# A change to a kernel

A Trainium2 kernel in raw Bass. Each change is traced through the code before it is run; then its result is given, and at the end why.

## The inputs

The reference program's inputs, by name, type and shape:

~~~text
L0_attn_a_x: float32 [8, 512, 128]
L0_attn_a_Wq: float32 [128, 128]
L0_attn_a_bq: float32 [128]
L0_attn_a_Wk: float32 [128, 128]
L0_attn_a_bk: float32 [128]
L0_attn_a_Wv: float32 [128, 128]
L0_attn_a_bv: float32 [128]
L0_attn_a_Wo: float32 [128, 128]
L0_attn_a_bo: float32 [128]
L0_attn_a_alpha: float32 [16, 5]
L0_attn_a_phi: float32 [16, 5]
L0_attn_a_temperature: float32 [1]
L0_attn_a_gamma: float32 [128]
L0_attn_a_beta: float32 [128]
L0_attn_b_Wq: float32 [128, 128]
L0_attn_b_bq: float32 [128]
L0_attn_b_Wk: float32 [128, 128]
L0_attn_b_bk: float32 [128]
L0_attn_b_Wv: float32 [128, 128]
L0_attn_b_bv: float32 [128]
L0_attn_b_dist_emb: float32 [511, 8]
L0_ffn_W_router: float32 [128, 8]
L0_ffn_W_up: float32 [8, 128, 512]
L0_ffn_W_down: float32 [8, 512, 128]
L0_ffn_W_sh_up: float32 [128, 512]
L0_ffn_W_sh_down: float32 [512, 128]
~~~

## The kernel

This version passes the check below. Parts that the changes do not touch are left out, as marked.

~~~python
from contextlib import ExitStack
import numpy as np
import concourse.bass as bass
from concourse import mybir
F32 = mybir.dt.float32
BF16 = mybir.dt.bfloat16
I32 = mybir.dt.int32
U32 = mybir.dt.uint32
ALU = mybir.AluOpType
ACT = mybir.ActivationFunctionType
AX = mybir.AxisListType
P = 128
B, L, D = 8, 512, 128
H, HD = 16, 8
QT = L // P
NT = B * QT
HG = 4
# ... lines 18 to 20 left out
FREQS = (31.0, 37.0, 41.0, 43.0, 47.0)
# ... lines 22 to 24 left out
E, HID = 8, 512
# ... lines 26 to 28 left out
MAX_POS = 256
FAR = 120.0
ACT_LAST = (0,)
LEFT = "hhmhlm"
RIGHT = "hmhlhm"
NR = len(LEFT) * HD
ODD = 64
FRAC = 24
# ... lines 37 to 39 left out
def build(nc, a):
    ctx = ExitStack()
    with ctx:
# ... lines 43 to 52 left out
        def sb(c, name, shape, dt=F32):
            return c.enter_context(nc.sbuf_tensor(name, shape, dt))
# ... lines 55 to 57 left out
        def sem(c, name):
            held.append(nc.alloc_semaphore(name=name))
            return held[-1]
# ... lines 61 to 65 left out
        ident = sb(ctx, "ident", [P, P])
        mv = sb(ctx, "mv", [P, NT, 2])
        rstd = sb(ctx, "rstd", [P, NT])
        with ExitStack() as c:
# ... lines 70 to 72 left out
            with ExitStack() as c2:
                X = sb(c2, "X", [P, NT, D])
                project_block(nc, sb, ps, sem, "a", a, X, V, ident, mv, rstd, dram, params, bound)
            wave_attention(nc, sb, ps, sem, a, V, ident, dram, params, bound)
        X = sb(ctx, "X2", [P, NT, D])
# ... lines 78 to 83 left out
        layer_norm(nc, sb, sem, "lnf2", X, mv, rstd)
        experts(nc, sb, ps, sem, "f2", a, X, ident, mv, rstd, dram)
        last_block(nc, sem, a, X)
def last_block(nc, sem, a, X):
    with ExitStack() as c:
# ... lines 89 to 91 left out
        def _(sp):
            sp.dma_start(a["out"].rearrange("b (t p) d -> p (b t) d", p=P), X[:]).then_inc(stored, 16)
            sp.wait_ge(stored, 16)
def layer_norm(nc, sb, sem, name, src, mv, rstd):
    with ExitStack() as c:
# ... lines 97 to 105 left out
        step = sem(c, name + "_step")
        block = c.enter_context(nc.Block())
        @block.vector
        def _(dve):
            for t in range(NT):
                dve.bn_stats(stats[:, t, :], src[:, t, :]).then_inc(stat, 1)
# ... lines 112 to 115 left out
            dve.tensor_scalar(var[:], mv[:, :, 1], 1e-5, None, ALU.add).then_inc(var_ready, 1)
# ... lines 117 to 124 left out
            dve.tensor_scalar(t2[:], t2[:], 1.5, None, ALU.add).then_inc(step, 1)
# ... lines 126 to 131 left out
def project_block(nc, sb, ps, sem, layer, a, X, V, ident, mv, rstd, dram, params, bound):
# ... lines 133 to 135 left out
    NS = len(sides)
    SPLIT = (0, 2 * QT, NT)
    with ExitStack() as c:
# ... lines 139 to 155 left out
        part = {(s, w): sb(c, f"{layer}_part{s}{w}", [P, 2, L], BF16) for s in range(NS) for w in "hml"}
# ... lines 157 to 200 left out
        t_loaded = sem(c, layer + "_t_loaded")
# ... lines 202 to 205 left out
        each = 16 * len(LEFT)
        @block.sync
        def _(sp):
            x = a["x"].rearrange("b (t p) d -> b p t d", p=P)
            def load_x(b):
                sp.dma_start(X[:, b * QT:(b + 1) * QT, :], x[b]).then_inc(x_loaded[b], 16)
            def send(b):
                u = b % 2
                for s, (_, dst, order) in enumerate(sides):
                    for r, w in enumerate(order):
# ... lines 216 to 221 left out
                        if wave:
                            sp.dma_start(
                                dram[dst][b * H:(b + 1) * H, r * HD:(r + 1) * HD, :],
                                part[s, w][:, u, :]).then_inc(stored[s][u], 16)
                        else:
                            sp.dma_start(
                                dram[dst][r * HD:(r + 1) * HD, :, b * H:(b + 1) * H, :]
                                .rearrange("d t h n -> h d t n"),
                                part[s, w][:, u, :].rearrange("p (t n) -> p t n", t=QT)).then_inc(stored[s][u], 16)
# ... lines 231 to 234 left out
            if wave:
                load_x(0)
                load_x(1)
                sp.dma_start(temp[:, 0:1], a["temperature"].to_broadcast((P, 1))).then_inc(small, 16)
                sp.dma_start(raw[:, 0, :], a["phi"].to_broadcast((P, H * NF))).then_inc(small, 16)
                sp.dma_start(raw[:, 1, :], a["alpha"].to_broadcast((P, H * NF))).then_inc(small, 16)
            for t, src in ((wq, "wq"), (wk, "wk"), (wv, "wv")):
                sp.dma_start(t[:], a[layer + "_" + src]).then_inc(small, 16)
            for t, src in ((bq, "bq"), (bk, "bk")):
                sp.dma_start(t[:], a[layer + "_" + src]).then_inc(small, 16)
            sp.dma_start(bv[:], a[layer + "_bv"].to_broadcast((P, D))).then_inc(small, 16)
            if wave:
# ... lines 247 to 249 left out
                sp.dma_start(t_full[:, 0, 0:WIN - 1], a["table_up"]).then_inc(t_loaded, 16)
                sp.dma_start(t_full[:, 1, 0:WIN - 1], a["table_down"]).then_inc(t_loaded, 16)
            for b in range(B):
                send(b)
                if wave and b == B - 2:
                    sp.wait_ge(t_step, 6)
                    for way, order in enumerate((LEFT, RIGHT)):
                        for r, w in enumerate(order):
                            sp.dma_start(dram["t_parts"][r * HD:(r + 1) * HD, way, :],
                                         t_part[w][:, way, :]).then_inc(t_stored, 16)
            for u in range(2):
                if not wave:
                    sp.wait_ge(v_stored[u], 16 * (B // 2))
                for s in range(NS):
                    sp.wait_ge(stored[s][u], each * (B // 2))
# ... lines 265 to 267 left out
        def _(dve):
            def statistics(k):
                lo, hi = SPLIT[k], SPLIT[k + 1]
                some = slice(lo, hi)
                for t in range(lo, hi):
                    if wave and t % QT == 0:
                        dve.wait_ge(x_loaded[t // QT], 16)
                    dve.bn_stats(stats[:, t, :], X[:, t, :]).then_inc(stat, 1)
# ... lines 276 to 279 left out
                dve.tensor_scalar(var[:, some], mv[:, some, 1], 1e-5, None, ALU.add).then_inc(var_ready, 1)
# ... lines 281 to 288 left out
                dve.tensor_scalar(t2[:, some], t2[:, some], 1.5, None, ALU.add).then_inc(norm, 1)
# ... lines 290 to 292 left out
            def normalise(b):
                if b >= 2:
                    dve.wait_ge(xT_ps, b - 1)
                for t in range(b * QT, (b + 1) * QT):
                    dve.tensor_scalar(xn[:, b % 2, t % QT, :], X[:, t, :], mv[:, t, 0:1], rstd[:, t:t + 1],
                                      ALU.subtract, ALU.mult).then_inc(xn_ready, 1)
            def take_values(b):
# ... lines 300 to 303 left out
                for t in range(QT):
                    dve.tensor_tensor(
                        V[:, b * GPB + 1:(b + 1) * GPB + 1, t, :, 0:HD] if wave else Vs[:, u, :, t, :, 0:HD],
                        psV[:, u, t, :].rearrange("p (g h d) -> p g h d", g=GPB, h=HG),
                        bv[:].rearrange("p (g h d) -> p g h d", g=GPB, h=HG), ALU.add).then_inc(v_taken, 1)
            def residues(b):
                u = b % 2
                for s in range(NS):
# ... lines 312 to 315 left out
                    dve.tensor_tensor(rest[s][:, u, :], full[s][:, u, :], part[s, "h"][:, u, :],
                                      ALU.subtract).then_inc(residue, 1)
            def lows(b):
                u = b % 2
                for s in range(NS):
                    dve.wait_ge(mid, b * NS + s + 1)
                    if b >= 2:
                        dve.wait_ge(stored[s][u], each * (b // 2))
                    dve.tensor_tensor(part[s, "l"][:, u, :], rest[s][:, u, :], part[s, "m"][:, u, :],
                                      ALU.subtract).then_inc(low, 1)
# ... lines 326 to 356 left out
            if wave:
                dve.wait_ge(topped, NS * B)
                dve.tensor_reduce(topr[:], top[:], AX.X, ALU.max).then_inc(topped, 1)
                dve.tensor_scalar(raw[:, 0, :], raw[:, 0, :], 1.0 / TWO_PI, None, ALU.mult).then_inc(prep, 1)
                dve.wait_ge(prep, 6)
                dve.tensor_scalar(turns[:], raw[:, 0, :], ROUND, ROUND, ALU.add, ALU.subtract).then_inc(prep, 1)
                dve.wait_ge(prep, 7)
                dve.tensor_tensor(raw[:, 0, :], raw[:, 0, :], turns[:], ALU.subtract).then_inc(prep, 1)
# ... lines 365 to 371 left out
                for f in range(NF):
                    dve.scalar_tensor_tensor(
                        out=later[:].rearrange("p (h f) -> p h f", f=NF)[:, :, f], in0=phases[:, :, 0],
                        scalar=-FREQS[0] / FREQS[f], in1=phases[:, :, f], op0=ALU.mult, op1=ALU.add).then_inc(prep, 1)
                dve.wait_ge(prep, 11 + NF)
                dve.tensor_copy(params[:, :, 2, :], later[:].rearrange("p (g n) -> p g n", g=GPB)).then_inc(prep, 1)
        if wave:
            @block.gpsimd
            def _(pool):
                pool.memset(ident[:], 0.0).then_inc(made, 1)
# ... lines 382 to 385 left out
                pool.wait_ge(t_loaded, 32)
# ... lines 387 to 390 left out
                pool.tensor_tensor(t_rest[:], t_full[:], t_part["h"][:], ALU.subtract).then_inc(t_step, 1)
# ... lines 392 to 394 left out
                pool.tensor_tensor(t_rest[:], t_rest[:], t_part["m"][:], ALU.subtract).then_inc(t_step, 1)
# ... lines 396 to 402 left out
        def _(act):
# ... lines 404 to 412 left out
            def take_side(b, s):
# ... lines 414 to 425 left out
                if b >= 2:
                    act.wait_ge(stored[s][u], each * (b // 2))
                act.copy(part[s, "h"][:, u, :], full[s][:, u, :]).then_inc(high, 1)
            def take_rest(b, s):
                act.wait_ge(residue, b * NS + s + 1)
                act.copy(part[s, "m"][:, b % 2, :], rest[s][:, b % 2, :]).then_inc(mid, 1)
# ... lines 432 to 473 left out
def wave_attention(nc, sb, ps, sem, a, V, ident, dram, params, bound):
    N = QT * L
    HALF = N // 2
    SR, AR = 2, 2 * HG
# ... lines 478 to 481 left out
    with ExitStack() as c:
# ... lines 483 to 520 left out
        def load(sp, g, u):
            for dst, src in ((qp, "qa_parts"), (kp, "ka_parts")):
                sp.dma_start(dst[:, u, :, :], dram[src][bass.ds(g * HG, HG), :, :]
                             .rearrange("h r n -> r h n")).then_inc(qk_loaded[u], 16)
# ... lines 525 to 570 left out
        def _(pe):
# ... lines 572 to 576 left out
            def make_scores(n, u, h, half):
                pe.wait_ge(s_ready, n * 2 + half + C_SREADY)
                for k in range(2):
                    kt = half * 2 + k
# ... lines 581 to 597 left out
            def pair(gg, last):
                for u in range(2):
                    g = gg * 2 + u
                    for h in range(HG):
# ... lines 602 to 609 left out
                        for f in range(PE_F):
                            pe.wait_ge(sine, n * NF + f + 1 + C_SINE)
                            for kt in range(QT):
                                if f == 0 and kt % 2 == 0:
                                    pe.wait_ge(added, n * ADDS - ADDS + kt // 2 + 1 + C_ADDED)
# ... lines 615 to 635 left out
        def _(act):
# ... lines 637 to 664 left out
            def pair(gg, last, general):
                for u in range(2):
                    g = gg * 2 + u
                    for h in range(HG):
                        n = g * HG + h
                        final = last and u == 1 and h == HG - 1
# ... lines 671 to 703 left out
        def _(dve):
            def make_turns(n, u, h, f, general):
                at = wave[:, h % 2, f, :]
                src, scalar, row = first[:, h % SR, :], FREQS[0] / FREQS[f], 2
                if general:
                    per, src, row = 1.0 / FREQS[f], s[:, h % SR, :], 0
                    k = n * (3 * NF) + 3 * f
                    dve.tensor_scalar(at, src, per, ROUND, ALU.mult, ALU.add).then_inc(reduced, 1)
                    dve.wait_ge(reduced, k + 1)
                    dve.tensor_scalar(at, at, ROUND, None, ALU.subtract).then_inc(reduced, 1)
                    dve.wait_ge(reduced, k + 2)
                    dve.scalar_tensor_tensor(out=at, in0=src, scalar=per, in1=at, op0=ALU.mult,
                                             op1=ALU.subtract).then_inc(reduced, 1)
                    dve.wait_ge(reduced, k + 3)
                    src, scalar = at, float(2 ** FRAC)
                dve.tensor_scalar(angle[:, h % 2, f, :], src, scalar, par[:, u, row, h * NF + f:h * NF + f + 1],
                                  ALU.mult, ALU.add).then_inc(turned if f < NF - 1 else last_turned, 1)
            def make_angles(n, u, h, gs, general):
                dve.wait_ge(s_ready, gs + (h + 1) * 2 + C_SREADY)
                per_head = NF - 1 if general else NF - 2
                for f in range(NF + 1):
# ... lines 725 to 732 left out
                    if f:
                        at = angle[:, h % 2, f - 1, :]
                        if f == 1 and not general:
                            at = first[:, h % SR, :]
# ... lines 737 to 742 left out
            def add_sine(n, u, h, f):
                dve.wait_ge(sine, n * NF + f + 1 + C_SINE)
                for half in range(2):
# ... lines 746 to 752 left out
                    dve.scalar_tensor_tensor(
                        out=score[:, u * HG + h, cols], in0=wave[:, h % 2, f, cols],
                        scalar=par[:, u, 1, h * NF + f:h * NF + f + 1], in1=other,
                        op0=ALU.mult, op1=ALU.add).then_inc(added, 1)
            def pair(gg, last, general):
                for u in range(2):
                    g = gg * 2 + u
                    for h in range(HG):
                        n = g * HG + h
                        final = last and u == 1 and h == HG - 1
# ... lines 763 to 785 left out
def wave_output(nc, sb, ps, sem, a, X, ident, mv, rstd, dram):
    with ExitStack() as c:
        Y = sb(c, "Y", [P, NT, D])
        with ExitStack() as c2:
# ... lines 790 to 810 left out
            def _(sp):
# ... lines 812 to 816 left out
                sp.dma_start(bo[:], a["bo"].to_broadcast((P, D))).then_inc(loaded, 16)
                sp.dma_start(X[:], a["x"].rearrange("b (t p) d -> p (b t) d", p=P)).then_inc(loaded, 16)
# ... lines 819 to 852 left out
            def _(dve):
                dve.wait_ge(loaded, 48)
                with dve.Fori(0, B) as b:
                    dve.wait_ge(g_ps, b + 3)
                    dve.tensor_scalar(orec[:, 0, :, :], psG[:, :, :, :, HD].rearrange("p q g h -> p q (g h)"),
                                      1e-10, None, ALU.add).then_inc(o_sum, 1)
# ... lines 859 to 862 left out
                    dve.tensor_tensor(oq[:].rearrange("p q (h d) -> p q h d", h=H),
                                      psG[:, :, :, :, 0:HD].rearrange("p q g h d -> p q (g h) d"),
                                      orec[:, 1, :, :].rearrange("p q (h o) -> p q h o", o=1)
                                      .to_broadcast((P, QT, H, HD)), ALU.mult).then_inc(o_ready, 1)
                    dve.wait_ge(y_ps, b + 1)
                    for qt in range(QT):
                        dve.tensor_tensor(Y[:, bass.ds(b * QT + qt, 1), :].rearrange("p a n -> p (a n)"),
                                          psY[:, qt, :], bo[:], ALU.add).then_inc(y_ready, 1)
        layer_norm(nc, sb, sem, "lny", Y, mv, rstd)
        with ExitStack() as c2:
# ... lines 873 to 879 left out
            def _(sp):
                sp.dma_start(gamma[:], a["gamma"].to_broadcast((P, D))).then_inc(loaded, 16)
                sp.dma_start(beta[:], a["beta"].to_broadcast((P, D))).then_inc(loaded, 16)
                sp.wait_ge(loaded, 32)
            @block.vector
            def _(dve):
                for t in range(NT):
                    dve.tensor_scalar(Y[:, t, :], Y[:, t, :], mv[:, t, 0:1], rstd[:, t:t + 1],
                                      ALU.subtract, ALU.mult).then_inc(step, 1)
# ... lines 889 to 893 left out
                dve.tensor_tensor(X[:], X[:], beta[:].rearrange("p (o d) -> p o d", o=1).to_broadcast(wide),
                                  ALU.add).then_inc(step, 1)
                dve.wait_ge(step, NT + 2)
                dve.tensor_tensor(X[:], X[:], Y[:], ALU.add).then_inc(step, 1)
def experts(nc, sb, ps, sem, name, a, X, ident, mv, rstd, dram):
# ... lines 899 to 903 left out
    R_BANK, K_BANK = 2, 3
# ... lines 905 to 909 left out
    with ExitStack() as c:
# ... lines 911 to 937 left out
        slot = sb(c, name + "_slot", [P, 2, NT], U32)
# ... lines 939 to 959 left out
        psR = pp[:, R_BANK, 0:NT * E].rearrange("p (t e) -> p t e", e=E)
# ... lines 961 to 970 left out
        step = sem(c, name + "_route_step")
# ... lines 972 to 1019 left out
        def _(pool):
# ... lines 1021 to 1050 left out
            for n in range(NSCAT):
# ... lines 1052 to 1054 left out
                pool.indirect_dma_start(
                    out=yg[:, n % RING_Y, :], out_offset=None, in_=y_d,
                    in_offset=bass.IndirectOffsetOnAxis(ap=slot[:, k, t:t + 1], axis=0)
                ).then_inc(gathered[n % RING_Y], 16)
        @block.vector
        def _(dve):
            wide = (P, NT, E)
            def over_experts(t):
                return t.rearrange("p (t o) -> p t o", o=1).to_broadcast(wide)
            def over_tokens(t):
                return t.rearrange("p (o e) -> p o e", o=1).to_broadcast(wide)
            for t in range(NT):
                dve.tensor_scalar(xn[:, t, :], X[:, t, :], mv[:, t, 0:1], rstd[:, t:t + 1],
                                  ALU.subtract, ALU.mult).then_inc(xn_ready, 1)
            dve.wait_ge(made, 10)
            dve.wait_ge(prob_ready, 1)
            dve.tensor_reduce(top[:, 0, :], prob[:], AX.X, ALU.max).then_inc(step, 1)
# ... lines 1072 to 1076 left out
            dve.tensor_reduce(best[:, 0, :], first[:], AX.X, ALU.max).then_inc(step, 1)
# ... lines 1078 to 1080 left out
            dve.scalar_tensor_tensor(out=rest[:], in0=first[:], scalar=-2.0, in1=prob[:],
                                     op0=ALU.mult, op1=ALU.add).then_inc(step, 1)
            dve.wait_ge(step, 6)
            dve.tensor_reduce(top[:, 1, :], rest[:], AX.X, ALU.max).then_inc(step, 1)
# ... lines 1085 to 1089 left out
            dve.tensor_reduce(best[:, 1, :], second[:], AX.X, ALU.max).then_inc(step, 1)
# ... lines 1091 to 1093 left out
            dve.tensor_tensor(mask[:], first[:], second[:], ALU.add).then_inc(mask_ready, 1)
            dve.tensor_tensor(total[:], top[:, 0, :], top[:, 1, :], ALU.add).then_inc(step, 1)
            dve.wait_ge(step, 12)
            dve.tensor_scalar(total[:], total[:], 1e-6, None, ALU.add).then_inc(step, 1)
# ... lines 1098 to 1100 left out
            dve.tensor_tensor(wts[:], top[:], total[:].rearrange("p (o t) -> p o t", o=1).to_broadcast((P, 2, NT)),
# ... lines 1102 to 1104 left out
            for k in range(5):
                dve.wait_ge(step, 16 + k)
                back = 2 ** k
                dve.tensor_tensor(scan[:, (k + 1) % 2, PAD:PAD + NT, :], scan[:, k % 2, PAD:PAD + NT, :],
                                  scan[:, k % 2, PAD - back:PAD + NT - back, :], ALU.add).then_inc(step, 1)
            dve.wait_ge(step, 21)
            dve.tensor_tensor(count[:], scan[:, 1, PAD + NT - 1, :], psK[:, 1, NT - 1, :], ALU.add).then_inc(step, 1)
            dve.tensor_tensor(rest[:], psK[:, 0, :, :], scan[:, 1, PAD:PAD + NT, :], ALU.add).then_inc(ranks_read, 1)
            dve.wait_ge(step, 22)
            dve.tensor_scalar(count[:], count[:], 1.0 / P, 0.498046875, ALU.mult, ALU.add).then_inc(step, 1)
            dve.wait_ge(step, 23)
            dve.tensor_scalar(tiles[:], count[:], ROUND, ROUND, ALU.add, ALU.subtract).then_inc(step, 1)
            dve.wait_ge(step, 24)
            dve.tensor_copy(upto[:, 0, HG:], tiles[:]).then_inc(step, 1)
            for k in range(3):
                dve.wait_ge(step, 25 + k)
                back = 2 ** k
                dve.tensor_tensor(upto[:, (k + 1) % 2, HG:], upto[:, k % 2, HG:],
                                  upto[:, k % 2, HG - back:HG + E - back], ALU.add).then_inc(step, 1)
            dve.wait_ge(step, 28)
            dve.tensor_tensor(base[:], upto[:, 1, HG:], tiles[:], ALU.subtract).then_inc(step, 1)
# ... lines 1126 to 1129 left out
            dve.tensor_tensor(rest[:], rest[:], over_tokens(base[:]), ALU.add).then_inc(step, 1)
# ... lines 1131 to 1134 left out
            dve.tensor_reduce(slotf[:, 0, :], first[:], AX.X, ALU.add).then_inc(step, 1)
            dve.tensor_reduce(slotf[:, 1, :], second[:], AX.X, ALU.add).then_inc(step, 1)
            dve.wait_ge(step, 35)
            dve.tensor_copy(slot[:], slotf[:]).then_inc(slots_ready, 1)
            dve.tensor_scalar(tilef[:], slotf[:], 1.0 / P, 0.498046875, ALU.mult, ALU.subtract).then_inc(step, 1)
            dve.wait_ge(step, 36)
            dve.tensor_scalar(tilef[:], tilef[:], ROUND, ROUND, ALU.add, ALU.subtract).then_inc(step, 1)
            dve.wait_ge(step, 37)
            dve.scalar_tensor_tensor(out=offset[:], in0=tilef[:], scalar=-float(P), in1=slotf[:],
                                     op0=ALU.mult, op1=ALU.add).then_inc(step, 1)
            dve.wait_ge(step, 38)
            def add_shared(b):
                dve.wait_ge(s_down, (b + 1) * HT)
                dve.tensor_tensor(X[:, b * QT:(b + 1) * QT, :], X[:, b * QT:(b + 1) * QT, :],
                                  pp[:, S_BANKS[b % 3], :].rearrange("p (t d) -> p t d", d=D),
                                  ALU.add).then_inc(s_added, 1)
# ... lines 1151 to 1164 left out
            dve.scalar_tensor_tensor(out=token[:], in0=pp[:, I_BANK, 0:TILES], scalar=float(P), in1=low[:],
                                     op0=ALU.mult, op1=ALU.add).then_inc(tokens_ready, 1)
            counts = (P, TILES, E)
            dve.tensor_tensor(past[:], ahead[:].rearrange("p (t o) -> p t o", o=1).to_broadcast(counts),
                              upto[:, 1, HG:].rearrange("p (o e) -> p o e", o=1).to_broadcast(counts),
                              ALU.is_ge).then_inc(step, 1)
            dve.wait_ge(step, 40)
            dve.tensor_reduce(owner[:], past[:], AX.X, ALU.add).then_inc(step, 1)
# ... lines 1173 to 1202 left out
            for n in range(NSCAT):
                t, k = divmod(n, 2)
# ... lines 1205 to 1209 left out
                dve.scalar_tensor_tensor(out=X[:, t, :], in0=yg[:, n % RING_Y, :], scalar=wts[:, k, t:t + 1],
                                         in1=X[:, t, :], op0=ALU.mult, op1=ALU.add).then_inc(combined, 1)
        @block.scalar
        def _(act):
# ... lines 1214 to 1217 left out
            act.activation(prob[:], psR, ACT.Sigmoid).then_inc(prob_ready, 1)
# ... lines 1219 to 1241 left out
        def _(pe):
            pe.wait_ge(wr_loaded, 16)
            for b in range(B + 1):
                if b < B:
                    if b >= 2:
                        pe.wait_ge(t_ready, b - 1)
                    for t in range(QT):
                        pe.wait_ge(xn_ready, b * QT + t + 1)
                        mm = pe.transpose(pp[:, b % 2, t * P:(t + 1) * P], xn[:, b * QT + t, :], ident[:])
                    mm.then_inc(t_ps, 1)
                if b:
                    pe.wait_ge(t_ready, b)
                    for t in range(QT):
                        mm = pe.matmul(psR[:, (b - 1) * QT + t, :], xnT[:, b - 1, t * P:(t + 1) * P], wr[:],
# ... lines 1256 to 1263 left out
            def shared_down(n):
                b, ht = divmod(n, HT)
# ... lines 1266 to 1273 left out
            SUMS = (16, 18, 20, 22)
            def sum_tokens(part):
                each = NT // len(SUMS)
                for t in range(part * each, (part + 1) * each):
# ... lines 1278 to 1283 left out
                if part == len(SUMS) - 1:
# ... lines 1285 to 1287 left out
            for n in range(B * HT):
# ... lines 1289 to 1297 left out
                if n in SUMS:
                    sum_tokens(SUMS.index(n))
            def turn_rows(g):
# ... lines 1301 to 1303 left out
                for t in range(GT):
                    mm = pe.transpose(pp[:, g % 2, t * P:(t + 1) * P], xsS[:, g % 3, t, :], ident[:])
                mm.then_inc(xs_turned, 1)
            def rows_up(i):
                g, t = divmod(i, GT)
# ... lines 1309 to 1320 left out
            def rows_down(i, e):
                g, t = divmod(i, GT)
# ... lines 1323 to 1328 left out
                                   start=(t == 0 and ht == 0), stop=(ht == HT - 1), skip_group_check=True)
                mm.then_inc(down, 1)
            pe.wait_ge(experts_loaded, 32)
            pe.wait_ge(owner_ready, 1)
            pe.wait_ge(ranks_read, 1)
            pe.wait_ge(s_added, B)
            pe.wait_ge(s_relued, B * HT)
            turn_rows(0)
            which = {}
            for i in range(TILES + 2):
                if i < TILES:
                    which[i] = rows_up(i)
                    if i % GT == 1 and i // GT + 1 < NG_T:
                        turn_rows(i // GT + 1)
                if i >= 2:
                    rows_down(i - 2, which[i - 2])
def distance_attention(nc, sb, ps, sem, a, X, ident, dram):
    PAIRS = P // 2
    NB = 2
    BH = NB * H
    NQ = B // NB * QT
    NU = NQ * QT
    ROWS = ODD + NR
    CH = 4
    CP = P // CH
    HB = BH // 4
    NPAIR = BH // 2
    RING = 3
# ... lines 1357 to 1402 stand in the diff
        mx = sb(c, "mx", [P, BH, QT])
        m = sb(c, "m", [P, BH])
        rec = sb(c, "drec", [P, H])
        ctxt = sb(c, "ctxt", [P, H, HD])
        oS = sb(c, "oS", [P, L])
        psR = ps(c, "psR", [P, RING, 2, L])
# ... lines 1409 to 1415 stand in the diff
        qb_ready = sem(c, "qb_ready")
        kb_ready = sem(c, "kb_ready")
        filled = sem(c, "filled")
        act_took = sem(c, "act_took")
        dve_took = sem(c, "dve_took")
        maxed = sem(c, "maxed")
        m_ready = sem(c, "m_ready")
        shifted = sem(c, "shifted")
        pv = sem(c, "pv")
        psO_clear = sem(c, "psO_clear")
        o_taken = sem(c, "o_taken")
        ctx_step = sem(c, "ctx_step")
        block = c.enter_context(nc.Block())
        @block.sync
        def _(sp):
            def load(dst, src, q, t, landed):
                g = q // QT
                for at in (0, ODD):
                    sp.dma_start(dst[at:at + NR, :, :],
                                 dram[src][:, t, g * BH:(g + 1) * BH, :]).then_inc(landed, 16)
            def load_q(q):
                if q >= 2:
# ... lines 1438 to 1446 stand in the diff
                for i in range(NB):
                    sp.dma_start(Vb[:, i, :, :, :, :].rearrange("p g t h d -> p (g t h d)"),
# ... lines 1449 to 1470 stand in the diff
                for odd in range(2):
                    rows = slice(odd * ODD, odd * ODD + NR)
                    pool.tensor_copy(
                        dst[rows, :, odd, :],
                        src[rows, :, :].rearrange("r h (n two) -> r n h two", two=2)[:, :, :, odd]
# ... lines 1476 to 1496 stand in the diff
                if n >= RING:
                    old = fills[n - RING]
                    if old in by_act:
                        pe.wait_ge(act_took, by_act[old])
                    else:
# ... lines 1502 to 1517 stand in the diff
                    pair = k * (CP // 2) + j
                    w = w0 - 2 * pair
                    out = slot[:, j // 8, :].rearrange("p (n h) -> p n h", h=BH)
                    mm = pe.matmul(out[:, 2 * (j % 8):2 * (j % 8) + 2, :], T[:, way, w:w + P],
                                   src[:, pair, :, :], start=(j % 8 == 0), stop=True,
# ... lines 1523 to 1542 stand in the diff
                        mm = pe.matmul(slot[:, i, kt * P:(kt + 1) * P], S[:, 2 * j + i, kt * P:(kt + 1) * P],
                                       ident[:], start=(kt == 0), stop=True, is_transpose=True,
                                       skip_group_check=True)
                mm.then_inc(filled, 1)
            def values(q, j):
                i, g = divmod(j, GPB)
                pe.wait_ge(act_took, by_act["e", q, 2 * j + 1])
                if g == 0:
                    if i == 0:
                        pe.wait_ge(v_loaded, 16 * NB * (q // QT + 1))
                    if q:
                        pe.wait_ge(o_taken, (q - 1) * NB + i + 1)
                for kt in range(QT):
                    for h in range(HG):
                        row, pair = h * (P // HG), q * NPAIR + 2 * j + h // 2
                        mm = pe.matmul(psO[row:row + VW, i, g, :], Vb[:, i, g, kt, h, :],
                                       W[:, pair % RING_W, h % 2, kt * P:(kt + 1) * P],
                                       start=(kt == 0), stop=(kt == QT - 1), skip_group_check=True)
                mm.then_inc(pv, 1)
            def outputs(q, i):
                pe.wait_ge(o_taken, q * NB + i + 1)
                slot = free_slot(fill["o", q, i])
                for g in range(GPB):
                    mm = pe.transpose(slot[:, 0, g * P:(g + 1) * P], oS[:, g * P:(g + 1) * P], ident[:])
                mm.then_inc(filled, 1)
            pe.wait_ge(t_loaded, 32)
            pe.wait_ge(zeroed, 2)
            pe.wait_ge(psO_clear, 1)
            for kind, i, k in plan:
                if kind in ("r1", "r2"):
                    positions(kind, i, k)
                elif kind == "c":
                    content(i, k)
                elif kind == "e":
# ... lines 1577 to 1592 stand in the diff
                n = fill["e", q, j]
                act.wait_ge(filled, n + 1)
                pair = q * NPAIR + j
                if pair >= RING_W:
                    act.wait_ge(pv, (pair - RING_W) // 2 + 1)
                act.activation(W[:, pair % RING_W, :, :].rearrange("p a n -> p (a n)"),
                               psR[:, n % RING, :, :].rearrange("p a n -> p (a n)"),
                               ACT.Exp, scale=1.0 / SHARP).then_inc(act_took, 1)
            def take(q, i):
                if q or i:
                    act.wait_ge(filled, fill["o", q - (i == 0), 1 - i] + 1)
                act.wait_ge(pv, q * NQUAD + (i + 1) * GPB)
                act.copy(oS[:], psO[:, i, :, :].rearrange("p g n -> p (g n)")).then_inc(o_taken, 1)
            for kind, i, k in plan:
                if kind in ("r1", "r2"):
                    keep(kind, i, k)
                elif kind == "e":
                    weigh(i, k)
                elif kind == "pv" and k % GPB == GPB - 1:
                    take(i, k // GPB)
# ... lines 1613 to 1640 stand in the diff
                n = fill["o", q, i]
                out = psR[:, n % RING, 0, :].rearrange("p (h n) -> p h n", n=P // HG)
                dve.wait_ge(filled, n + 1)
                dve.reciprocal(rec[:], out[:, :, HD]).then_inc(ctx_step, 1)
                dve.wait_ge(ctx_step, at + 1)
                dve.tensor_tensor(ctxt[:], out[:, :, 0:HD],
                                  rec[:].rearrange("p (h a) -> p h a", a=1).to_broadcast((P, H, HD)),
                                  ALU.mult).then_inc(dve_took, 1)
# ... lines 1649 to 1670 stand in the diff
          "L0_attn_b_bk", "L0_attn_b_bv", "L0_ffn_W_router"]
def kernel(**inputs):
    import concourse.bacc as _bacc
    from concourse.bass_utils import run_bass_kernel_spmd as _run
    x = {k: np.asarray(v) for k, v in inputs.items()}
    col, row = (P, 1), (1, -1)
    distance = np.arange(-(L - 1), L)
    at = MAX_POS - 1 + distance
    at = np.where(at < 0, at + 2 * MAX_POS - 1, at)
    at = np.minimum(at, 2 * MAX_POS - 2)
    table = x["L0_attn_b_dist_emb"][at].T
    data = {
        "x": x["L0_attn_a_x"],
        "temperature": x["L0_attn_a_temperature"].reshape(1, 1),
        "phi": x["L0_attn_a_phi"].reshape(row),
        "alpha": x["L0_attn_a_alpha"].reshape(row),
        "wo": x["L0_attn_a_Wo"].T,
        "bo": x["L0_attn_a_bo"].reshape(row),
        "gamma": x["L0_attn_a_gamma"].reshape(row),
        "beta": x["L0_attn_a_beta"].reshape(row),
        "w_router": x["L0_ffn_W_router"],
        "w_up": x["L0_ffn_W_up"].transpose(1, 0, 2),
        "w_sh_up": x["L0_ffn_W_sh_up"],
        "w_down": x["L0_ffn_W_down"].reshape(E, HT, P, D).transpose(2, 0, 1, 3),
        "w_sh_down": x["L0_ffn_W_sh_down"].reshape(HT, P, D).transpose(1, 0, 2),
        "table_up": table,
        "table_down": table[:, ::-1],
    }
    for layer in "ab":
        for w in "qkv":
            data[f"{layer}_w{w}"] = x[f"L0_attn_{layer}_W{w}"].T
            data[f"{layer}_b{w}"] = x[f"L0_attn_{layer}_b{w}"].reshape(row if w == "v" else col)
    data = {f"in_{k}": np.ascontiguousarray(v) for k, v in data.items()}
    nc = _bacc.Bacc("TRN2", target_bir_lowering=False, num_devices=1)
    a = {k[3:]: nc.dram_tensor(k, v.shape, mybir.dt.from_np(v.dtype), kind="ExternalInput").ap()
         for k, v in data.items()}
    a["out"] = nc.dram_tensor("out_dram", (B, L, D), F32, kind="ExternalOutput").ap()
# ... lines 1708 to 1710 left out
~~~

## The check

Each version is built for the chip and then run in the instruction-level simulator with its race detector on. The run must end, and the outputs must be finite and agree with the reference within bounds. A version can fail by a data race, a semaphore race, a deadlock, NaN or inf, wrong values, a read of memory that it has not written, or a refusal by the build. The simulator fills memory that was never written with NaN and refuses most reads of bytes that still belong to an earlier tile.

## Change 1, to the kernel above

~~~diff
--- before.py
+++ after.py
@@ -1357,46 +1357,87 @@
     NQUAD = BH // HG
     RING_W = 4
     LAG = 2
-    def unit_steps(u):
-        q, kt = divmod(u, QT)
-        out = []
-        if u < NU:
-            for k in range(CH):
-                out.append(("r1", u, k))
-        if kt == 0 and q:
-            if u < NU:
-                out += [("r2", u, k) for k in range(2)]
-            for j in range(NPAIR):
-                out.append(("e", q - 1, j))
+    KS = QT - 1
+    KB = 2
+    def tile_of(u):
+        q, t = divmod(u, QT)
+        return t if (q % QT + q // QT) % 2 == 0 else QT - 1 - t
+    def with_scores(u, others):
+        out, each = [], len(others) // 4
+        for k in range(4):
+            out.append(("c", u, k))
+            out += others[k * each:(k + 1) * each]
+            if k:
+                out.append(("max", u, k - 1))
+        return out + [("max", u, 3)]
+    def tile_steps(q):
+        u = q * QT
+        last = u + QT - 1
+        out = with_scores(u, [("r2", u + 1, k) for k in range(CH)])
+        for v in (u + 1, u + 2):
+            out += with_scores(v, [(kind, v + 1, k) for kind in ("r1", "r2") for k in range(CH)])
+        after = [u + QT, u + QT + 1] if q + 1 < NQ else []
+        early = [("r1", after[0], k) for k in range(CH)] if after else []
+        late = [("r1", after[1], k) for k in range(CH)] if after else []
+        out += [("c", last, 0), ("max", last, 0), ("sub", q, 0), ("sub", q, 1)]
+        for k in range(4):
+            if k < 3:
+                out += [("c", last, k + 1), ("max", last, k + 1)]
+            for j in range(4 * k, 4 * k + 4):
+                out.append(("e", q, j))
                 if j % 2 and j > LAG:
-                    out.append(("pv", q - 1, j // 2 - LAG // 2))
-                if u < NU and j in (1, 3):
-                    out.append(("r2", u, 2 + j // 2))
+                    out.append(("pv", q, j // 2 - LAG // 2))
+                if j + 2 < NPAIR:
+                    out.append(("sub", q, j + 2))
+                if j in (1, 3, 6, 8) and early:
+                    out.append(early.pop(0))
+                if j >= 10 and late:
+                    out.append(late.pop(0))
                 if j == NPAIR // 2 + LAG + 1:
-                    out.append(("o", q - 1, 0))
-            if u < NU:
-                out += [("c", u, k) for k in range(LAG)]
-            out.append(("pv", q - 1, NQUAD - 1))
-            if u < NU:
-                out += [("c", u, k) for k in range(LAG, 4)]
-            out.append(("o", q - 1, 1))
-        else:
-            out += [("r2", u, k) for k in range(CH)]
-            out += [("c", u, k) for k in range(4)]
-        return out
-    plan = [step for u in range(NU + 1) for step in unit_steps(u)]
-    fills = [step for step in plan if step[0] != "pv"]
+                    out.append(("o", q, 0))
+        final = [("r2", after[0], k) for k in range(CH)] if after else []
+        return out + final[0:1] + [("pv", q, NQUAD - 1)] + final[1:3] + [("o", q, 1)] + final[3:4]
+    plan = [(kind, u, k) for kind, u in (("r1", 0), ("r1", 1), ("r2", 0)) for k in range(CH)]
+    plan += [step for q in range(NQ) for step in tile_steps(q)]
+    fills = [step for step in plan if step[0] in ("r1", "r2", "c", "e", "o")]
     fill = {step: n for n, step in enumerate(fills)}
     by_act = {step: n + 1 for n, step in enumerate(s for s in fills if s[0] in ("r1", "r2", "e"))}
     by_dve = {step: n + 1 for n, step in enumerate(s for s in fills if s[0] in ("c", "o"))}
+    def first_uses(buffers):
+        there, out = {}, {}
+        for u in range(NU):
+            at, tile = tile_of(u) % buffers, (u // (QT * QT), tile_of(u))
+            was, last = there.get(at, (None, None))
+            if was != tile:
+                out[u] = last
+            there[at] = (tile, u)
+        return out
+    k_loads, k_spreads = first_uses(KS), first_uses(KB)
+    def k_landed(u):
+        return sum(1 for v in k_loads if v <= u and tile_of(v) % KS == tile_of(u) % KS)
+    def spread_steps():
+        for q in range(NQ):
+            if q == 0:
+                yield "q", 0
+                yield "k", 0
+                yield "k", 1
+            elif q % QT == 0:
+                yield "q", q
+                yield "k", q * QT + 1
+                yield "k", q * QT
+            for t in (2, 3):
+                yield "k", q * QT + t
+            if (q + 1) % QT and q + 1 < NQ:
+                yield "q", q + 1
+    spreads = list(spread_steps())
+    k_order = [u for kind, u in spreads if kind == "k"]
     with ExitStack() as c:
         T = sb(c, "T", [ROWS, 2, WIN], BF16)
         qs = sb(c, "qs", [ROWS, 2, BH, P], BF16)
-        ks = sb(c, "ks", [ROWS, 2, BH, P], BF16)
-        qb = sb(c, "qb", [ROWS, 2, PAIRS, 2, BH], BF16)
-        kb = sb(c, "kb", [ROWS, 2, PAIRS, 2, BH], BF16)
-        r1 = sb(c, "r1", [P, BH, P])
-        r2 = sb(c, "r2", [P, BH, P])
+        ks = sb(c, "ks", [ROWS, KS, BH, P], BF16)
+        qb = sb(c, "qb", [ROWS, PAIRS, 2, BH], BF16)
+        kb = sb(c, "kb", [ROWS, KB, PAIRS, 2, BH], BF16)
+        r1 = sb(c, "r1", [P, 2, BH, P])
         S = sb(c, "S", [P, BH, L])
         W = sb(c, "W", [P, RING_W, 2, L])
         Vb = sb(c, "Vb", [P, NB, GPB, QT, HG, VW])
@@ -1409,7 +1450,7 @@
         psO = ps(c, "psDO", [P, NB, GPB, P])
         t_loaded = sem(c, "t_windows_loaded")
         qs_loaded = [sem(c, f"qs_loaded{i}") for i in range(2)]
-        ks_loaded = [sem(c, f"ks_loaded{i}") for i in range(2)]
+        ks_loaded = [sem(c, f"ks_loaded{i}") for i in range(KS)]
         v_loaded = sem(c, "vb_loaded")
         rows_zeroed = sem(c, "rows_zeroed")
         zeroed = sem(c, "zeroed")
@@ -1438,9 +1479,9 @@
                     sp.wait_ge(filled, fill["c", (q - 2) * QT + QT - 1, 3] + 1)
                 load(qs[:, q % 2, :, :], "qb_parts", q, q % QT, qs_loaded[q % 2])
             def load_k(u):
-                if u >= 2:
-                    sp.wait_ge(filled, fill["c", u - 2, 3] + 1)
-                load(ks[:, u % 2, :, :], "kb_parts", u // QT, u % QT, ks_loaded[u % 2])
+                if k_loads[u] is not None:
+                    sp.wait_ge(filled, fill["c", k_loads[u], 3] + 1)
+                load(ks[:, tile_of(u) % KS, :, :], "kb_parts", u // QT, tile_of(u), ks_loaded[tile_of(u) % KS])
             def load_v(g):
                 if g:
                     sp.wait_ge(pv, g * QT * NQUAD)
@@ -1449,22 +1490,30 @@
                                  dram["v_b"][g * NB + i, :, :]).then_inc(v_loaded, 16)
             sp.wait_ge(rows_zeroed, 1)
             load_q(0)
+            sp.wait_ge(rows_zeroed, 2)
+            load_k(0)
             sp.wait_ge(rows_zeroed, 3)
-            load_k(0)
             for at in (0, ODD):
                 sp.dma_start(T[at:at + NR, :, at // ODD:WIN],
                              dram["t_parts"][:, :, 0:WIN - at // ODD]).then_inc(t_loaded, 16)
-            sp.wait_ge(rows_zeroed, 5)
+            for u in (1, 2):
+                sp.wait_ge(rows_zeroed, 3 + u)
+                load_k(u)
+            sp.wait_ge(rows_zeroed, 6)
+            load_q(1)
+            load_v(0)
             for u in range(NU):
-                if u:
-                    load_k(u)
-                if u % QT == 1 and u // QT + 1 < NQ:
-                    load_q(u // QT + 1)
-                if u % (QT * QT) == 2:
-                    load_v(u // (QT * QT))
-            for landed, n in ((t_loaded, 32), (v_loaded, 16 * B), (qs_loaded[0], 16 * NQ), (qs_loaded[1], 16 * NQ),
-                              (ks_loaded[0], 16 * NU), (ks_loaded[1], 16 * NU)):
+                for v in k_loads:
+                    if k_loads[v] == u:
+                        load_k(v)
+                if u % QT == QT - 1 and u // QT + 2 < NQ:
+                    load_q(u // QT + 2)
+                if (u + 1) % (QT * QT) == 0 and u + 1 < NU:
+                    load_v((u + 1) // (QT * QT))
+            for landed, n in ((t_loaded, 32), (v_loaded, 16 * B), (qs_loaded[0], 16 * NQ), (qs_loaded[1], 16 * NQ)):
                 sp.wait_ge(landed, n)
+            for at in range(KS):
+                sp.wait_ge(ks_loaded[at], 32 * sum(1 for u in k_loads if tile_of(u) % KS == at))
         @block.gpsimd
         def _(pool):
             def spread(dst, src, ready):
@@ -1476,21 +1525,26 @@
                     ).then_inc(ready, 1)
             def spread_q(q):
                 pool.wait_ge(qs_loaded[q % 2], 32 * (q // 2 + 1))
-                if q >= 2:
-                    pool.wait_ge(filled, fill["r1", (q - 2) * QT + QT - 1, CH - 1] + 1)
-                spread(qb[:, q % 2, :, :, :], qs[:, q % 2, :, :], qb_ready)
+                if q:
+                    pool.wait_ge(filled, fill["r1", q * QT - 1, CH - 1] + 1)
+                spread(qb, qs[:, q % 2, :, :], qb_ready)
             def spread_k(u):
-                pool.wait_ge(ks_loaded[u % 2], 32 * (u // 2 + 1))
-                if u >= 2:
-                    pool.wait_ge(filled, fill["r2", u - 2, CH - 1] + 1)
-                spread(kb[:, u % 2, :, :, :], ks[:, u % 2, :, :], kb_ready)
-            pool.memset(kb[:], 0.0).then_inc(zeroed, 1)
+                kt = tile_of(u)
+                pool.wait_ge(ks_loaded[kt % KS], 32 * k_landed(u))
+                if k_spreads[u] is not None:
+                    pool.wait_ge(filled, fill["r2", k_spreads[u], CH - 1] + 1)
+                spread(kb[:, kt % KB, :, :, :], ks[:, kt % KS, :, :], kb_ready)
+            pool.memset(kb[:, 0, :, :, :], 0.0).then_inc(zeroed, 1)
             pool.wait_ge(zeroed, 2)
-            spread_q(0)
-            for u in range(NU):
-                spread_k(u)
-                if u % QT == 2 and u // QT + 1 < NQ:
-                    spread_q(u // QT + 1)
+            for kind, i in spreads:
+                if kind == "q":
+                    spread_q(i)
+                elif i in k_spreads:
+                    spread_k(i)
+                if (kind, i) == ("k", 0):
+                    pool.wait_ge(kb_ready, 2)
+                    pool.memset(kb[:, 1, :, :, :], 0.0).then_inc(zeroed, 1)
+                    pool.wait_ge(zeroed, 3)
         @block.tensor
         def _(pe):
             def free_slot(n):
@@ -1502,16 +1556,16 @@
                         pe.wait_ge(dve_took, by_dve[old])
                 return psR[:, n % RING, :, :]
             def positions(kind, u, k):
-                q, kt = divmod(u, QT)
+                q, kt = u // QT, tile_of(u)
                 qt = q % QT
                 if kind == "r1":
-                    src, way, w0 = qb[:, q % 2, :, :, :], 1, L - 1 + P * kt - P * qt
+                    src, way, w0 = qb, 1, L - 1 + P * kt - P * qt
                     if k == 0:
                         pe.wait_ge(qb_ready, 2 * (q + 1))
                 else:
-                    src, way, w0 = kb[:, u % 2, :, :, :], 0, L - 1 + P * qt - P * kt
-                    if k == 0:
-                        pe.wait_ge(kb_ready, 2 * (u + 1))
+                    src, way, w0 = kb[:, kt % KB, :, :, :], 0, L - 1 + P * qt - P * kt
+                    if k == 0 and u in k_spreads:
+                        pe.wait_ge(kb_ready, 2 * (k_order.index(u) + 1))
                 n = fill[kind, u, k]
                 slot = free_slot(n)
                 for j in range(CP // 2):
@@ -1523,20 +1577,21 @@
                                    skip_group_check=True)
                 mm.then_inc(filled, 1)
             def content(u, k):
-                q = u // QT
+                q, kt = u // QT, tile_of(u)
                 if k == 0:
                     pe.wait_ge(act_took, by_act["r1", u, CH - 1])
+                    pe.wait_ge(ks_loaded[kt % KS], 32 * k_landed(u))
                 slot = free_slot(fill["c", u, k]).rearrange("p a (h n) -> p (a h) n", n=P)
                 for j in range(HB):
                     h = k * HB + j
-                    pe.matmul(slot[:, j, :], qs[:, q % 2, h, :], ks[:, u % 2, h, :], start=(j % HG == 0),
+                    pe.matmul(slot[:, j, :], qs[:, q % 2, h, :], ks[:, kt % KS, h, :], start=(j % HG == 0),
                               stop=False, skip_group_check=True)
                 for j in range(HB):
-                    mm = pe.matmul(slot[:, j, :], r1[:, k * HB + j, :], ident[:], start=False, stop=True,
+                    mm = pe.matmul(slot[:, j, :], r1[:, u % 2, k * HB + j, :], ident[:], start=False, stop=True,
                                    is_transpose=True, skip_group_check=True)
                 mm.then_inc(filled, 1)
             def turn(q, j):
-                pe.wait_ge(shifted, q * BH + 2 * j + 2)
+                pe.wait_ge(shifted, q * NPAIR + j + 1)
                 slot = free_slot(fill["e", q, j])
                 for i in range(2):
                     for kt in range(QT):
@@ -1577,16 +1632,15 @@
                     turn(i, k)
                 elif kind == "pv":
                     values(i, k)
-                else:
+                elif kind == "o":
                     outputs(i, k)
         @block.scalar
         def _(act):
             def keep(kind, u, k):
                 n = fill[kind, u, k]
                 act.wait_ge(filled, n + 1)
-                if kind == "r2" and u:
-                    act.wait_ge(dve_took, by_dve["c", u - 1, 3])
-                dst = r1 if kind == "r1" else r2
+                kt = tile_of(u)
+                dst = r1[:, u % 2, :, :] if kind == "r1" else S[:, :, kt * P:(kt + 1) * P]
                 act.copy(dst[:, :, k * CP:(k + 1) * CP],
                          psR[:, n % RING, :, :].rearrange("p a (n h) -> p h (a n)", h=BH)).then_inc(act_took, 1)
             def weigh(q, j):
@@ -1613,28 +1667,28 @@
         @block.vector
         def _(dve):
             def add(u, k):
-                kt = u % QT
-                hs = slice(k * HB, (k + 1) * HB)
+                kt = tile_of(u)
+                part = S[:, k * HB:(k + 1) * HB, kt * P:(kt + 1) * P]
                 n = fill["c", u, k]
                 dve.wait_ge(filled, n + 1)
                 if k == 0:
                     dve.wait_ge(act_took, by_act["r2", u, CH - 1])
-                dve.tensor_tensor(S[:, hs, kt * P:(kt + 1) * P],
-                                  psR[:, n % RING, :, :].rearrange("p a (h n) -> p (a h) n", n=P),
-                                  r2[:, hs, :], ALU.add).then_inc(dve_took, 1)
+                dve.tensor_tensor(part, psR[:, n % RING, :, :].rearrange("p a (h n) -> p (a h) n", n=P), part,
+                                  ALU.add).then_inc(dve_took, 1)
             def maximum(u, k):
-                q, kt = divmod(u, QT)
+                q, kt = u // QT, tile_of(u)
                 hs = slice(k * HB, (k + 1) * HB)
                 dve.wait_ge(dve_took, by_dve["c", u, k])
                 dve.tensor_reduce(mx[:, hs, kt], S[:, hs, kt * P:(kt + 1) * P], AX.X, ALU.max).then_inc(maxed, 1)
-                if kt < QT - 1:
-                    return
-                dve.wait_ge(maxed, 4 * u + k + 1)
-                dve.tensor_reduce(m[:, hs], mx[:, hs, :], AX.X, ALU.max).then_inc(m_ready, 1)
-                dve.wait_ge(m_ready, 4 * q + k + 1)
-                for h in range(k * HB, (k + 1) * HB):
-                    dve.tensor_scalar(S[:, h, :], S[:, h, :], m[:, h:h + 1], None,
-                                      ALU.subtract).then_inc(shifted, 1)
+                if u % QT == QT - 1:
+                    dve.wait_ge(maxed, 4 * u + k + 1)
+                    dve.tensor_reduce(m[:, hs], mx[:, hs, :], AX.X, ALU.max).then_inc(m_ready, 1)
+            def subtract(q, j):
+                hs = slice(2 * j, 2 * j + 2)
+                dve.wait_ge(m_ready, 4 * q + j // 4 + 1)
+                dve.tensor_tensor(S[:, hs, :], S[:, hs, :],
+                                  m[:, hs].rearrange("p (h a) -> p h a", a=1).to_broadcast((P, 2, L)),
+                                  ALU.subtract).then_inc(shifted, 1)
             def context(q, i):
                 at = (q * NB + i) * 2
                 b, qt = q // QT * NB + i, q % QT
@@ -1649,22 +1703,22 @@
                 dve.wait_ge(dve_took, by_dve["o", q, i])
                 dve.tensor_tensor(X[:, b * QT + qt, :], X[:, b * QT + qt, :],
                                   ctxt[:].rearrange("p h d -> p (h d)"), ALU.add).then_inc(ctx_step, 1)
-            for i in range(2):
-                dve.memset(qs[32:64, i, :, :], 0.0).then_inc(rows_zeroed, 1)
+            dve.memset(qs[32:64, 0, :, :], 0.0).then_inc(rows_zeroed, 1)
+            dve.memset(ks[32:64, 0, :, :], 0.0).then_inc(rows_zeroed, 1)
+            dve.memset(T[:], 0.0).then_inc(rows_zeroed, 1)
+            dve.memset(qb[:], 0.0).then_inc(zeroed, 1)
+            for i in range(1, KS):
                 dve.memset(ks[32:64, i, :, :], 0.0).then_inc(rows_zeroed, 1)
-                if i == 0:
-                    dve.memset(T[:], 0.0).then_inc(rows_zeroed, 1)
-                    dve.memset(qb[:], 0.0).then_inc(zeroed, 1)
+            dve.memset(qs[32:64, 1, :, :], 0.0).then_inc(rows_zeroed, 1)
             dve.memset(psO[:], 0.0).then_inc(psO_clear, 1)
             for kind, i, k in plan:
                 if kind == "c":
                     add(i, k)
-                    if k == 3:
-                        if i % QT == 0 and i:
-                            context(i // QT - 1, 1)
-                        for block_of_heads in range(4):
-                            maximum(i, block_of_heads)
-                elif kind == "o" and (k == 0 or i == NQ - 1):
+                elif kind == "max":
+                    maximum(i, k)
+                elif kind == "sub":
+                    subtract(i, k)
+                elif kind == "o":
                     context(i, k)
 INPUTS = ["L0_attn_a_x", "L0_attn_a_bq", "L0_attn_a_bk", "L0_attn_a_bv", "L0_attn_a_bo", "L0_attn_a_alpha",
           "L0_attn_a_phi", "L0_attn_a_temperature", "L0_attn_a_gamma", "L0_attn_a_beta", "L0_attn_b_bq",
~~~

### Trace

1. Diff by hunk.
 - Plan: adds `tile_of`, `with_scores`, `tile_steps`, `first_uses`, `k_landed`, `spread_steps`; `max` and `sub` become plan steps.
 - Buffers: `ks` 2 to 3 slots, `qb` 2 to 1, `kb` stays 2, `r1` becomes two slots, `r2` goes and its data lands in `S`.
 - Semaphores: `ks_loaded` has 3 entries.
 - Sync: loads follow `k_loads`; `load_v(0)` moves before the loop.
 - Pool: spreads follow `spreads`; the `kb` memset is split, giving a third `zeroed`.
 - PE: new indices, a `ks_loaded` wait in `content`, `shifted` counted per pair.
 - ACT: `keep` writes `r1[u%2]` or `S`, and loses its `dve_took` wait.
 - DVE: in-place add, `subtract` per pair, new memset order, `context` at its own step.

2. Space in `distance_attention`, bytes per partition. `ks` grows by 32*128*2 = 8192, `qb` shrinks by 64*2*32*2 = 8192. `r1` and `r2` held 16384 each; the new `r1` holds 32768. Net zero.

3. Tile order. q0 takes tiles 0,1,2,3; q1 3,2,1,0; q3 3,2,1,0; q4 (0+1 odd) 3,2,1,0 of the next group; q5 0,1,2,3. With three slots, `k_loads` is {0:None, 1:None, 2:None, 3:0, 7:4, 11:8, 15:12, 16:15, 17:13, 18:14, 19:16, ...}. With two, `k_spreads` is {0,1:None, 2:0, 3:1, 6:4, 7:5, 10:8, 11:9, 14:12, 15:13, 16:14, 17:15, 18:16, 19:17, 22:20, ...}.

4. Does `k_order` count spreads that never run? Spreads yield k 0,1,2,3,6,7,10,11,14,15,17,16,18,19,22,23. All are keys of `k_spreads`. At q8 (forward, after forward q7) 33 then 32 are yielded; 32 has last 30 and 33 has last 31, both keys. So `elif i in k_spreads` never skips, and `kb_ready >= 2*(index+1)` counts exactly. r2(6) waits for 10, reached by k6.

5. Can a `ks` load overwrite bytes Pool still reads? Load 3 enters slot 0 after `fill["c", 0, 3]`. PE reaches c(0) after r2(0), which waited `kb_ready` 2 from k0's spread. Load 18 over tile 1 waits c(14,3), behind r2(14), which waited for k14. Load 17 waits c(13,3); the last spread from slot 2 was k10, waited for by r2(10). Each slot's next load also follows every wait on its former count, so `32 * k_landed(u)` has one meaning: u=16 gives loads 0,3,7,11,15,16, value 192.

6. Sync queue blocking. At u=15 the order is load_k(16), load_q(5), then `load_v(1)`, which waits `pv` 32. pv(3,7) stands after r2(16,0), needing k17 and k16; loads 17 (issued at u=13) and 16 precede the V wait. r1(16) and r1(17) use load_q(4), issued at u=11. Load 19 is needed only by r2(19), in q4. No cycle here. The final waits match: qs 8*32 = 256, V 128, ks by `k_loads`.

7. Single `qb`: `spread_q(q)` waits for `fill["r1", q*QT-1, 3]`, the last r1 of q-1, placed in the third tile's scores. The first r1 of q comes at j=1 of the later loop. Pool reaches `spread_q(1)` after k2 (r2(0)) and k3 (r2(1), load 3 after c(0,3)), all earlier. At q3, `spread_q(4)` comes before k17 and k16, and k17's r2(15) is in u=14's scores. PE never needs a spread that waits on a later PE step.

8. Zeroing. Pool memsets `kb[:,0]`, DVE `qb`; PE waits `zeroed` 2. Could the third increment meet that wait wrongly? It follows `pool.wait_ge(zeroed, 2)`, so it cannot stand in for either. `kb[:,1]` is memset, then `pool.wait_ge(zeroed, 3)` precedes k1's spread, and r2(1) waits `kb_ready` 4. `rows_zeroed` runs qs0=1, ks0=2, T=3, ks1=4, ks2=5, qs1=6, matching the sync waits 1,2,3,4,5,6.

9. `r1[u%2]`: does ACT overwrite what `content(u-2)` still reads? r1(u+2) is placed inside the scores of u+1, after c(u,3). Early r1(u+4) follows c(u+2,3). Late r1(u+5) shares a slot with `last`; c(last,3) comes at the head of k=2, before j=8, while late starts at j=10. ACT waits `filled` for the r1 fill. The Trainium skill's TensorE page says matmuls start and complete in program order, so that count covers the earlier content.

10. Removing the `dve_took` wait: r2 now goes into `S`. Within one q the four tiles are distinct columns. r2(u+4,0) is the first write to the next q's columns, and stands after e(q,15). ACT's `filled` wait then covers every transpose reading `S`, and each e waited `shifted` for its subtract. Closed by `act.wait_ge(filled, n + 1)` with the position of `final`.

11. In-place chain on DVE. `add` waits `act_took` of r2(u,3), always earlier in plan. `maximum` waits `dve_took`; its `maxed` count 4u+k+1 fits the sequential max steps. At u%4==3 all four `mx` columns exist, whichever tile is last. `subtract` j waits `m_ready` 4q+j//4+1; block k subtracts at most j=4k+5, whose max is k+1, emitted at that block's head. For j=15, max(last,3) was at k=2. `shifted` rises once per pair, so `q * NPAIR + j + 1` is exact. The add reads one PSUM tensor and writes fp32 to SBUF; subtract broadcasts `m` over L from partition 0. Both are legal.

12. Ring order. `fills` excludes max, sub and pv. PE, ACT and DVE walk the same plan, so `by_act` and `by_dve` match. Is there a forward dependency? sub(j) precedes e(j); pv index j//2-1 at odd j; weigh j=6 needs pv 2 in count, pv(1) at j=5. o(q,0) at j=11 follows pv(3) at j=9. take(q,1) waits o(q,0), o(q,1) follows pv(7). `context` runs in (q,0),(q,1) order, matching `at`. Early pops at 1,3,6,8 and late at 10 to 13 empty both lists; the last q has empty lists. No forward wait appears.

13. First tile: r1(0), r1(1), r2(0) are in the preamble; r2(1) comes in u=0's scores, r1(2) and r2(2) in u=1's. Each fill is produced once, before its reader. `qs` rows for q+2 load after c(4q+3,3), past the spread that read them. Lines 1408 and the end of `context` are partly unseen but not altered there.

14. Weighing. The riskiest access is ACT writing r2 of the next query tile straight into `S`, closed by its `filled` wait behind e(q,15). Next is the group boundary order 17 before 16, which the counts of steps 4 to 6 close. No fault was found, so the forecast is that the version passes.

Verdict before the run: it passes the check (chance of passing: 86 in 100).

### Result

The version passed the check. It also gave the right result on a Trainium2 chip.

## Why change 1 passed

A near version failed with a data race:

~~~text
RaceCondition: Serialization hazard (Pool instruction with Q7 core 0 writing SBUF partitions 64-79 then Pool instruction with Q7 core 4 writing SBUF partitions 64-79): the earlier instruction is Pool instruction #619 and engine Pool is only synchronized with Pool instructions through #615 when the current instruction issues; two Q7 cores both reading, or both writing, the same 16 SBUF partitions at the same time can corrupt data and hang the Pool engine (seen on trn2 hardware). Make the Pool engine wait for the earlier instruction's completion before it issues the current one.
Earlier instruction:
[cut]
~~~

From that version to this one:

~~~diff
--- before.py
+++ after.py
@@ -1543,4 +1543,5 @@
                     spread_k(i)
                 if (kind, i) == ("k", 0):
+                    pool.wait_ge(kb_ready, 2)
                     pool.memset(kb[:, 1, :, :, :], 0.0).then_inc(zeroed, 1)
                     pool.wait_ge(zeroed, 3)
~~~

Splitting the memset of `kb` puts a Pool memset after Pool spreads, and that is where the change most easily breaks. `spread` writes in two halves, `slice(odd * ODD, odd * ODD + NR)`: partitions 0-47 and 64-111. Q7 cores are counted from each operand's start, so in the second half core 0 writes partitions 64-79. `pool.memset(kb[:, 1, :, :, :], 0.0)` starts at partition 0 and covers 112 rows, so there core 4 writes 64-79.

The deciding rule is in the message: two Q7 cores must not write the same 16 partitions at once, so Pool must wait for the earlier instruction's completion. The GPSIMD page agrees that consecutive Pool instructions are no barrier between cores. A different `kb` slot does not help, because the hazard goes by partitions.

`pool.wait_ge(kb_ready, 2)` closes it: the spread of tile 0 increments `kb_ready` once per half, so 2 means both are done. Without that line the message names core 0, then core 4, on 64-79; #619 is likely that second half and the later instruction the memset. `pool.wait_ge(zeroed, 3)` guards the memset against the next spread. In the kernel before the change, the whole `kb` was memset before any spread, followed by `pool.wait_ge(zeroed, 2)`.

The trace in hindsight. No step reached the riskiest point. Step 8 came nearest: it followed the third `zeroed` and the wait after the memset, but not `pool.wait_ge(kb_ready, 2)` before it, nor which Q7 cores serve partitions 64-79. Step 14's choice of riskiest access, r2 into `S`, is therefore not the one the near version shows.

Step 7 is false in "At q3, `spread_q(4)` comes before k17 and k16": for q = 3, `(q + 1) % QT` is 0, so nothing is yielded there. `("q", 4)` is yielded in the q = 4 round, still ahead of 17 and 16.

The other recounted values stand: 192 for u = 16, `pv` 32, `kb_ready` 10 for r2(6). Step 6's "Load 19 is needed only by r2(19)" is too narrow, since `content` of 19 waits for it and reads it too, but that is also in q4 and later in the plan. Step 13 is wrong that line 1408 and the end of `context` are partly unseen: line 1408 is the printed `psR = ps(c, "psR", [P, RING, 2, L])`, and the listing and the diff together print all of `context`.

To carry over. When a Pool memset is moved behind Pool copies that start at another partition, work out which Q7 core serves each 16 partitions in both instructions, and check for a wait on the copies' completion even if the bytes differ.
